# A change to a kernel

A Trainium2 kernel in raw Bass. Each change is traced through the code before it is run; then its result is given, and at the end why.

## The inputs

From the reference program:

~~~python
kernel_name = 'mk_perceiver_d1_seqx_r4_68ec63'
~~~

The reference program's inputs, by name, type and shape:

~~~text
x: float32 [32, 32, 256]
ctx_1024: float32 [32, 257, 256]
mask_Bx1x1xS2_if1: int32 [32, 1, 1, 257]
L0_xattn_Wq: float32 [256, 256]
L0_xattn_bq: float32 [256]
L0_xattn_Wk: float32 [256, 256]
L0_xattn_bk: float32 [256]
L0_xattn_Wv: float32 [256, 256]
L0_xattn_bv: float32 [256]
L0_xattn_Wo: float32 [256, 256]
L0_xattn_bo: float32 [256]
L0_attn_Wq: float32 [256, 256]
L0_attn_Wk: float32 [256, 256]
L0_attn_Wv: float32 [256, 256]
L0_attn_Wo: float32 [256, 256]
L0_attn_bo: float32 [256]
L0_ffn_gate_w: float32 [256, 8]
L0_ffn_w1: float32 [8, 256, 1024]
L0_ffn_w2: float32 [8, 1024, 256]
~~~

## The kernel

This version passes the check below. Parts that the changes do not touch are left out, as marked.

~~~python
from contextlib import ExitStack
import concourse.bass as bass
from concourse import mybir
import numpy as np
ALU = mybir.AluOpType
ACT = mybir.ActivationFunctionType
F32 = mybir.dt.float32
BF16 = mybir.dt.bfloat16
I32 = mybir.dt.int32
X = mybir.AxisListType.X
B, S, D = 32, 32, 256
KEYS = 257
H, DK = 16, 16
E, CAP, HID = 8, 8, 1024
# ... lines 15 to 17 left out
TILES = B // BT
# ... lines 19 to 24 left out
HC = HID // P
NEG = -10000.0
CONSTS = [("ident", P), ("headmask", 8), ("diag", P), ("expand", HG * DK), ("rep", S), ("cos", DK), ("sin", DK),
# ... lines 28 to 34 left out
def tables():
# ... lines 36 to 41 left out
    a["expand"] = (p[:, None] // S == np.arange(HG * DK)[None] // DK)
# ... lines 43 to 45 left out
    a["cos"] = np.repeat(np.cos(ang), 2, axis=1)
    sign = np.where(np.arange(DK) % 2 == 0, -1.0, 1.0)
    a["sin"] = np.repeat(np.sin(ang), 2, axis=1) * sign
# ... lines 49 to 56 left out
    def __init__(self, sem, steps, base=0):
        self.sem, self.n, self.base = sem, len(steps), base
        self.at = {s: k + 1 for k, s in enumerate(steps)}
    def done(self, t, step):
        return t * self.n + (self.base + self.at[step])
# ... lines 62 to 65 left out
def perceiver(nc, a, out):
    ctx = ExitStack()
    with ctx:
# ... lines 69 to 82 left out
        gate = sb("gate", [P, C, E])
# ... lines 84 to 93 left out
        x_all = sb("x_all", [P, TILES, D])
# ... lines 95 to 110 left out
        hT = blocks[:].rearrange("p i (j n) -> p i j n", j=HC)
# ... lines 112 to 122 left out
        x1 = sb("x1", [P, D])
# ... lines 124 to 128 left out
        x2 = sb("x2", [P, D])
        hold = sb("hold", [P, 1])
        xn = sb("xn", [P, D])
# ... lines 132 to 147 left out
        gmx = sb("gmx", [P, 1])
        gex = sb("gex", [P, E])
        gsm = sb("gsm", [P, 1])
        gri = sb("gri", [P, 1])
        gp = sb("gp", [P, E])
        dsp = sb("dsp", [P, E, S])
        cgt = sb("cgt", [P, E, S])
        cge = sb("cge", [P, E, S])
        rank = sb("rank", [P, E])
        sel = sb("sel", [P, E, BT * CAP])
        selw = sb("selw", [P, E, BT * CAP])
        xin = sb("xin", [P, C, E, TILES * BT * CAP])
        selT = sb("selT", [P, TILES, 2, P])
        w1s = [sb(f"w1s{i}", [P, C, HID]) for i in range(2)]
        w2s = [sb(f"w2s{i}", [P, HC, D]) for i in range(2)]
# ... lines 163 to 166 left out
        mbk = [bank(f"mbk{i}") for i in range(2)]
        s_const, s_w, s_x, s_mask = (sem(n) for n in ("s_const", "s_w", "s_x", "s_mask"))
        s_ctx, s_mrow, s_mst = sem("s_ctx"), sem("s_mrow"), sem("s_mst")
        s_w1, s_w2 = ([sem(f"s_w{j}_{i}") for i in range(2)] for j in (1, 2))
# ... lines 171 to 173 left out
        pro_xn = sig("pro_xn", ["xn"])
        pro_xT = sig("pro_xT", ["xT"])
# ... lines 176 to 198 left out
        dve_a = sig("dve_a", ["last", "plus", "norm", "att", "x1"])
        dve_s = sig("dve_s", ["stats", "aggr", "xn", "xT", "cos", "sin0", "sin1", "rope", "scaled", "max", "sub",
                              "sum", "rinv", "probs", "turned", "mask0", "mask1", "sum0", "sum1", "x2", "kept"])
        pool_s = sig("pool_s", ["x1b", "var", "rstd", "kblk0", "kblk1"])
        act_s = sig("act_s", ["v0", "v1", "v2", "v3", "qk", "exp"])
        pe_x = sig("pe_x", ["xT", "qk", "v", "qkT", "scores", "pv", "projected"])
        dve_g = sig("dve_g", ["stats", "aggr", "xn", "xT", "max", "rinv", "p", "spread", "gt", "ge", "gt_m",
                              "ge_m", "both", "rank", "sel", "selw", "xin0", "xin1", "selT"])
        pool_g = sig("pool_g", ["var", "rstd"])
        act_g = sig("act_g", ["exp"])
        pe_g = sig("pe_g", ["xT", "logits", "others", "xin0", "xin1", "selT"])
        EQ = 4
        pe_h = sig("pe_h", [f"h{e}{j}" for e in range(EQ) for j in range(HC // 2)])
        act_h = sig("act_h", [f"h{e}{j}" for e in range(EQ) for j in range(HC // 2)])
# ... lines 213 to 225 left out
        def ring_read(t, s, n):
            u = place[(id(s), n)]
            last, step = uses[u - 2]
            return (last.sem, last.done(t, step)) if u >= 2 else (last.sem, last.whole(t))
# ... lines 230 to 242 left out
        def _(sp):
            sp.dma_start(cst[:], a["consts"]).then_inc(s_const, 16)
            sp.dma_start(mask_i[:], a["mask"]).then_inc(s_mask, 16)
            sp.dma_start(x_all[:], a["x"].rearrange("(t p) d -> p t d", p=P)).then_inc(s_x, 16)
            for dst, n in ((wq, "wq"), (wk, "wk"), (wv, "wv"), (wo, "wo"), (wqkv, "wqkv"), (wo2, "wo2"), (gate, "gate")):
                sp.dma_start(dst[:], a[n].rearrange("(c p) n -> p c n", p=P)).then_inc(s_w, 16)
            sp.dma_start(ctx_last[:], a["ctx_last"].rearrange("(c p) n -> p c n", p=P)).then_inc(s_w, 16)
            sp.dma_start(cols[:], a["cols"].rearrange("p (j c) -> p j c", c=C)).then_inc(s_w, 16)
            for j in range(2):
                sp.dma_start(bo_b[:, j, :], a["bo"][j].partition_broadcast(P)).then_inc(s_w, 16)
            ctx_d = a["ctxT"].rearrange("t (c p) n -> t p c n", p=P)
            def load_tile(t):
                if later(t):
                    sp.wait_ge(pe_v.sem, pe_v.whole(t))
                src = ctx_d[t] if isinstance(t, int) else ctx_d[bass.ds(t, 1)].rearrange("t p c n -> (t p) c n")
                sp.dma_start(ctxT, src).then_inc(s_ctx, 16)
                if later(t):
                    sp.wait_ge(pe_s.sem, pe_s.whole(t))
                sp.dma_start(mrow[0:1, :], terms[bass.ds(t, 1), :]).then_inc(s_mrow, 16)
# ... lines 262 to 269 stand in the diff
            sp.dma_start(a["mask_terms"], mask_b[:]).then_inc(s_mst, 16)
            sp.wait_ge(s_mst, 16)
            sp.wait_ge(pro.sem, pro.done(0, "mrow0"))
            load_tile(0)
            load_expert(0)
            load_expert(1)
            with sp.Fori(1, TILES) as t:
                load_tile(t)
            for e in range(2, E):
                load_expert(e)
            for t in range(TILES):
                sp.wait_ge(dve_f.sem, dve_f.done(t, "f"))
                sp.dma_start(out[t * P:(t + 1) * P, :], fin[:, t % 2, :]).then_inc(s_out[t % 2], 16)
            for i in range(2):
                sp.wait_ge(s_out[i], 16 * TILES // 2)
        @block.tensor
        def _(pe):
# ... lines 287 to 295 left out
            for t in range(TILES):
                pe.wait_ge(pro_xn.sem, pro_xn.done(t, "xn"))
                if t >= 2:
                    pe.wait_ge(pro_xT.sem, pro_xT.done(t - 2, "xT"))
                for c in range(C):
                    m = pe.transpose(mbk[t % 2][:, c * P:(c + 1) * P], xn1[:, t % 2, c * P:(c + 1) * P], ident)
                m.then_inc(pro_t.sem, 1)
                if t % 4 == 3:
                    n = t // 4
                    pe.wait_ge(pro_xT.sem, pro_xT.done(t, "xT"))
# ... lines 306 to 314 left out
            pe.wait_ge(pro_xT.sem, pro_xT.done(TILES - 1, "xT"))
            pe.wait_ge(pro.sem, pro.done(0, "row1"))
            def keys(t, i):
                if later(t) or i >= 2:
                    pe.wait_ge(*ring_read(t, act_k, f"k{i}"))
                c, (o, n) = i // 3, PIECES[i % 3]
                for j in range(C):
                    m = mm(ring_bank(act_k, f"k{i}")[:, 0:n], wk[:, j, c * P:(c + 1) * P], ctxT[:, j, o:o + n],
                           start=(j == 0), stop=(j == C - 1))
                m.then_inc(pe_k.sem, 1)
# ... lines 325 to 353 left out
            def attend(t, p):
                b, c = p // 2, p % 2
                if p == 0:
                    if later(t):
                        pe.wait_ge(dve_a.sem, dve_a.whole(t))
                if p == 4:
                    pe.wait_ge(dve_o.sem, dve_o.done(t, "mask0"))
                pe.wait_ge(turned[p % 2].sem, turned[p % 2].done(t, f"t{p}"))
                pe.wait_ge(dve_v.sem, dve_v.done(t, f"v{b}"))
                for gg in range(2):
                    g = 2 * c + gg
                    for kt in range(KT):
                        m = mm(obk[64 * gg:64 * gg + 64, c * 256 + (b % 2) * P:c * 256 + (b % 2 + 1) * P],
# ... lines 367 to 373 stand in the diff
                for k, r in enumerate((rep_r, rep_p)):
                    for g in range(G):
                        o = k * 256 + (g // 2) * P
# ... lines 377 to 382 stand in the diff
                m.then_inc(pe_e.sem, 1)
            def self_xT(u):
                pe.wait_ge(dve_s.sem, dve_s.done(u, "xn"))
                for c in range(C):
                    m = pe.transpose(mbk[1][:, c * P:(c + 1) * P], xn[:, c * P:(c + 1) * P], ident)
                m.then_inc(pe_x.sem, 1)
            def self_qkv(u):
                pe.wait_ge(dve_s.sem, dve_s.done(u, "xT"))
                for o, n, bk in ((0, 512, mbk[0]), (512, D, mbk[1])):
                    for j in range(C):
                        m = mm(bk[:, 0:n], xT2[:, j, :], wqkv[:, j, o:o + n], start=(j == 0), stop=(j == C - 1))
                    m.then_inc(pe_x.sem, 1)
            def self_qkT(u):
                pe.wait_ge(dve_s.sem, dve_s.done(u, "rope"))
                for j in range(4):
                    m = pe.transpose(mbk[0][:, j * P:(j + 1) * P], rot_a[:, j * P:(j + 1) * P], ident)
                m.then_inc(pe_x.sem, 1)
            def self_scores(u):
                pe.wait_ge(act_s.sem, act_s.done(u, "qk"))
                pe.wait_ge(pool_s.sem, pool_s.done(u, "kblk1"))
                for b in range(BT):
                    for c in range(C):
                        m = mm(mbk[0][S * b:S * b + S, c * 256:(c + 1) * 256], qk2[:, 0, c, S * b:S * b + S],
                               kblk[:, c, b, :], start=True, stop=True)
                m.then_inc(pe_x.sem, 1)
            def self_attend(u):
                pe.wait_ge(dve_s.sem, dve_s.done(u, "turned"))
                pe.wait_ge(act_s.sem, act_s.done(u, "v3"))
                for g in range(G):
                    for b in range(BT):
                        m = mm(mbk[g // 2][64 * (g % 2):64 * (g % 2) + 64, b * P:(b + 1) * P],
                               vz[:, b, g * 64:(g + 1) * 64], pT2[:, g * P:(g + 1) * P], start=True, stop=True)
                m.then_inc(pe_x.sem, 1)
            def self_project(u):
                pe.wait_ge(dve_s.sem, dve_s.done(u, "sum1"))
                for j in range(C):
                    m = mm(mbk[0][:, 0:D], att2[:, j, :], wo2[:, j, :], start=(j == 0), stop=(j == C - 1))
                m.then_inc(pe_x.sem, 1)
            def route_xT(w):
                pe.wait_ge(dve_g.sem, dve_g.done(w, "xn"))
                for c in range(C):
                    m = pe.transpose(mbk[0][:, c * P:(c + 1) * P], xn3[:, c * P:(c + 1) * P], ident)
                m.then_inc(pe_g.sem, 1)
            def route_logits(u, w):
                if u is not None:
                    pe.wait_ge(act_s.sem, act_s.done(u, "v3"))
                pe.wait_ge(dve_g.sem, dve_g.done(w, "xT"))
                for j in range(C):
                    m = mm(mbk[1][:, 0:E], xT3[:, j, :], gate[:, j, :], start=(j == 0), stop=(j == C - 1))
                m.then_inc(pe_g.sem, 1)
            def route_others(w):
                pe.wait_ge(dve_g.sem, dve_g.done(w, "spread"))
                mm(mbk[1][:, 0:E * S], k_("batch_ones"), dsp[:].rearrange("p e s -> p (e s)"),
                   start=True, stop=True).then_inc(pe_g.sem, 1)
            def route_gather(u, w):
                pe.wait_ge(dve_g.sem, dve_g.done(w, "selw"))
                for c in range(C):
                    mm(mbk[1][:, c * 256:(c + 1) * 256], xn3[:, c * P:(c + 1) * P],
                       sel[:].rearrange("p e s -> p (e s)"), start=True, stop=True).then_inc(pe_g.sem, 1)
                if u is not None:
                    pe.wait_ge(dve_s.sem, dve_s.done(u, "scaled"))
                flat = selw[:].rearrange("p e s -> p (e s)")
                for k in range(2):
# ... lines 446 to 497 stand in the diff
            def hidden(r, k, e):
                for j in range(HC // 2):
                    if k:
                        pe.wait_ge(act_h.sem, act_h.done(r, f"h{k - 1}{j}"))
                    for jj in range(2):
                        for c in range(C):
                            o = (2 * j + jj) * P
                            m = mm(hbk[j][:, jj * 256:(jj + 1) * 256], w1s[k % 2][:, c, o:o + P],
                                   xin[:, c, e, :] if isinstance(e, int) else
                                   xin[:, c, bass.ds(e, 1), :].rearrange("p e n -> p (e n)"),
# ... lines 508 to 513 stand in the diff
                else:
                    if later(r):
                        pe.wait_ge(dve_y.sem, dve_y.whole(r))
                for half in range(2):
                    for j in range(HC):
                        m = mm(mbk[k % 2][:, half * D:(half + 1) * D], hT[:, k % 2, j, half * P:(half + 1) * P],
                               w2s[k % 2][:, j, :], start=(j == 0), stop=(j == HC - 1))
# ... lines 521 to 528 stand in the diff
                result(r, EQ - 1)
            with pe.Fori(0, E // EQ) as r:
                experts(r)
            for t in range(TILES):
                pe.wait_ge(dve_y.sem, dve_y.done(1, f"y{EQ - 1}{BT - 1}"))
                if t >= 2:
                    pe.wait_ge(dve_f.sem, dve_f.done(t - 2, "f"))
                for r in range(2):
                    m = mm(mbk[t % 2][:, 0:D], selT[:, t, r, :], ys[:, t, r, :], start=(r == 0), stop=(r == 1))
                m.then_inc(pe_f.sem, 1)
        @block.scalar
        def _(act):
            A = act.activation
            act.wait_ge(s_w, 16 * N_W)
            act.wait_ge(pro.sem, pro.done(0, "bqs"))
            for n in range(2):
                for c in range(C):
                    act.wait_ge(pro_q.sem, pro_q.done(0, f"q{n}{c}"))
                    A(qT[:, c, n * 512:(n + 1) * 512], sbk[c][:], ACT.Identity, bias=bqs[:, c:c + 1],
                      scale=0.25).then_inc(pro_qe.sem, 1)
            def keys(t, i):
                act.wait_ge(pe_k.sem, pe_k.done(t, f"k{i}"))
                c, (o, n) = i // 3, PIECES[i % 3]
                A(kT[:, c, o:o + n], ring_bank(act_k, f"k{i}")[:, 0:n], ACT.Identity,
                  bias=cols[:, 1, c:c + 1]).then_inc(act_k.sem, 1)
            def exps(t, i):
# ... lines 555 to 568 left out
                A(probs[:, p % 2, i % 2, :], sbk[i % 3][:, 0:KEYS], ACT.Exp, bias=nmax[:, i:i + 1],
                  accum_out=rsum[:, g, b:b + 1]).then_inc(act_exp.sem, 1)
            def turn(t, p):
# ... lines 572 to 577 left out
                A(pT[:, p % 2].rearrange("p g n -> p (g n)"), ring_bank(turned[1], f"t{p}")[:], ACT.Copy
                  ).then_inc(turned[1].sem, 1)
            def self_v(u):
                act.wait_ge(pe_x.sem, pe_x.done(u, "v"))
                for b in range(BT):
                    A(vz[S * b:S * b + S, b, :], mbk[1][S * b:S * b + S, 0:D], ACT.Copy).then_inc(act_s.sem, 1)
            def self_qk(u):
                act.wait_ge(pe_x.sem, pe_x.done(u, "qkT"))
                A(qk2[:].rearrange("p k c n -> p (k c n)"), mbk[0][:], ACT.Copy).then_inc(act_s.sem, 1)
            def self_exp(u):
                act.wait_ge(dve_s.sem, dve_s.done(u, "sub"))
                A(ex[:], sc[:], ACT.Exp).then_inc(act_s.sem, 1)
            def body(t, u, w):
# ... lines 591 to 612 stand in the diff
            def experts(r):
                for k in range(EQ):
                    for j in range(HC // 2):
                        act.wait_ge(pe_h.sem, pe_h.done(r, f"h{k}{j}"))
                        A(hT[:, k % 2, 2 * j:2 * j + 2, :].rearrange("p j n -> p (j n)"), hbk[j][:], ACT.Gelu
                          ).then_inc(act_h.sem, 1)
            with act.Fori(0, E // EQ) as r:
                experts(r)
        @block.gpsimd
        def _(pool):
            pool.wait_ge(pro.sem, pro.done(0, "mv"))
# ... lines 624 to 630 left out
            def block_diagonal(dst, src, sig):
                pool.tensor_tensor(dst.rearrange("p b (h q) -> p b h q", h=8),
                                   over(src.rearrange("p (b q) -> p b q", b=BT), 8, 2),
                                   over(over(k_("headmask"), BT, 1), S, 3), ALU.mult).then_inc(sig.sem, 1)
            def queries(t):
                if later(t):
                    pool.wait_ge(pe_s.sem, pe_s.whole(t))
                for c in range(C):
                    src = qT[:, c, bass.ds(t * P, P)]
                    block_diagonal(qblk[:, c], src, pool_q)
            def last(t, i):
                b, g, p = i // G, i % G, i // 2
                pool.wait_ge(act_exp.sem, act_exp.done(t, f"e{i}"))
                if i == 0:
                    if later(t):
                        pool.wait_ge(pe_e.sem, pe_e.whole(t))
                pool.tensor_tensor(rep_p[:, g, b * S:(b + 1) * S], k_("rep"),
                                   probs[:, p % 2, i % 2, KEYS - 1:KEYS].broadcast_to([P, S]), ALU.mult
                                   ).then_inc(pool_last.sem, 1)
            def repeat(t):
                pool.wait_ge(dve_r.sem, dve_r.done(t, "rinv"))
                pool.tensor_tensor(rep_r[:].rearrange("p g (b q) -> p (g b) q", b=BT), over(k_("rep"), G * BT, 1),
# ... lines 653 to 663 stand in the diff
                    pool.wait_ge(dve_s.sem, dve_s.done(u, "aggr"))
# ... lines 665 to 682 stand in the diff
            def step(ins, sig):
                ins.then_inc(sig.sem, 1)
            TT, TS, RED = dve.tensor_tensor, dve.tensor_scalar, dve.tensor_reduce
            dve.wait_ge(s_mask, 16)
            TS(mask_f[:], mask_i[:], 0.0, -3e38, ALU.is_equal, ALU.mult).then_inc(pro.sem, 1)
            dve.wait_ge(pro.sem, pro.done(0, "mask0"))
            TS(mask_b[:], mask_f[:], 4.0, None, ALU.mult).then_inc(pro.sem, 1)
            dve.memset(mrow[:], 0.0).then_inc(pro.sem, 1)
            dve.memset(row0[:], 0.0).then_inc(pro.sem, 1)
            dve.wait_ge(pro.sem, pro.done(0, "row0"))
            dve.memset(row0[0:1, :], 1.0).then_inc(pro.sem, 1)
# ... lines 694 to 696 left out
            TS(bqs[:], cols[:, 0, :], 0.25, None, ALU.mult).then_inc(pro.sem, 1)
            dve.memset(vz[:], 0.0).then_inc(pro.sem, 1)
            dve.wait_ge(s_x, 16)
            for t in range(TILES):
                i = dve.bn_stats(st1[:, t, :], x_all[:, t, :])
# ... lines 702 to 709 left out
            def first_xT(t):
                dve.wait_ge(pro_t.sem, pro_t.done(t, "t"))
                dve.tensor_copy(xT1[:, :, t * P:(t + 1) * P],
                                mbk[t % 2][:, 0:D].rearrange("p (c n) -> p c n", c=C)).then_inc(pro_xT.sem, 1)
            for t in range(TILES):
                if t >= 2:
                    dve.wait_ge(pro_t.sem, pro_t.done(t - 2, "t"))
                TS(xn1[:, t % 2, :], x_all[:, t, :], mv1[:, t, 0:1], rstd1[:, t:t + 1], ALU.subtract, ALU.mult
# ... lines 718 to 724 left out
            dve.wait_ge(pro_xn.sem, pro_xn.done(TILES - 1, "xn"))
            for t in range(TILES):
                TT(x_all[:, t, :], x_all[:, t, :], bo_b[:, 0, :], ALU.add).then_inc(pro_xbo.sem, 1)
# ... lines 728 to 744 left out
                dve.tensor_copy(pT[:, p % 2].rearrange("p g n -> p (g n)"), ring_bank(turned[0], f"t{p}")[:]
                                ).then_inc(turned[0].sem, 1)
            def heads(t, half):
                if half:
                    dve.wait_ge(dve_o.sem, dve_o.done(t, "sum0"))
                else:
                    if later(t):
                        dve.wait_ge(dve_a.sem, dve_a.whole(t))
                dve.wait_ge(pe_o.sem, pe_o.done(t, f"o{4 * half + 3}"))
                TT(masked[:].rearrange("p (m n) -> p m n", m=4), obk[:].rearrange("p (m n) -> p m n", m=4), diag,
                   ALU.mult).then_inc(dve_o.sem, 1)
# ... lines 756 to 762 stand in the diff
                dve.wait_ge(pe_e.sem, pe_e.done(t, "expanded"))
                TT(m8, obk[:, n:2 * n].rearrange("p (cb q) -> p cb q", q=S),
                   over(vlast[:, t].rearrange("p c b -> p (c b)") if isinstance(t, int) else
                        vlast[:, bass.ds(t, 1)].rearrange("p t c b -> p (t c b)"), S, 2), ALU.mult).then_inc(dve_a.sem, 1)
                dve.wait_ge(dve_a.sem, dve_a.done(t, "last"))
                m4 = masked[:, 0:n].rearrange("p (c h n) -> p c h n", c=C, h=2)
                TT(m4, m4, att_u[:].rearrange("p h c n -> p c h n"), ALU.add).then_inc(dve_a.sem, 1)
                dve.wait_ge(dve_a.sem, dve_a.done(t, "plus"))
                TT(masked[:, 0:n], obk[:, 0:n], masked[:, 0:n], ALU.mult).then_inc(dve_a.sem, 1)
# ... lines 772 to 777 stand in the diff
            def norm(sig, t, src, made, at, dst, k, pool_sig):
                dve.wait_ge(made, at)
                dve.bn_stats(st[:, k, :], src).then_inc(sig.sem, 1)
                dve.wait_ge(sig.sem, sig.done(t, "stats"))
                dve.memset(hold[:], 0.0)
                dve.bn_aggr(mv[:, k, :], st[:, k, :]).then_inc(sig.sem, 1)
                dve.wait_ge(pool_sig.sem, pool_sig.done(t, "rstd"))
                dve.wait_ge(sig.sem, sig.done(t, "aggr"))
                TS(dst, src, mv[:, k, 0:1], rstd[:, k:k + 1], ALU.subtract, ALU.mult).then_inc(sig.sem, 1)
            def self_xT(u):
                dve.wait_ge(pe_x.sem, pe_x.done(u, "xT"))
                dve.tensor_copy(xT2[:].rearrange("p c n -> p (c n)"), mbk[1][:, 0:D]).then_inc(dve_s.sem, 1)
            def self_rope(u):
                dve.wait_ge(pe_x.sem, pe_x.done(u, "qk"))
                heads2 = 2 * H
                m = mbk[0][:].rearrange("p (n d) -> p n d", d=DK)
                TT(rot_a[:].rearrange("p (n d) -> p n d", d=DK), m, over(k_("cos"), heads2, 1), ALU.mult
                   ).then_inc(dve_s.sem, 1)
                m2, r2 = (y[:].rearrange("p (n d two) -> p two n d", two=2, d=DK // 2) for y in (mbk[0], rot_b))
                sin2 = k_("sin").rearrange("p (d two) -> p two d", two=2)
                for z in range(2):
                    TT(r2[:, z], m2[:, 1 - z], over(sin2[:, z], heads2, 1), ALU.mult).then_inc(dve_s.sem, 1)
                dve.wait_ge(dve_s.sem, dve_s.done(u, "sin1"))
                TT(rot_a[:], rot_a[:], rot_b[:], ALU.add).then_inc(dve_s.sem, 1)
            def self_softmax_a(u):
                dve.wait_ge(pe_x.sem, pe_x.done(u, "scores"))
                dve.scalar_tensor_tensor(sc[:], mbk[0][:].rearrange("p (h k) -> p h k", h=H), 1.0 / DK,
                                         over(k_("causal"), H, 1), ALU.mult, ALU.add).then_inc(dve_s.sem, 1)
                dve.wait_ge(dve_s.sem, dve_s.done(u, "scaled"))
                RED(mx2[:], sc[:], X, ALU.max).then_inc(dve_s.sem, 1)
                dve.wait_ge(dve_s.sem, dve_s.done(u, "max"))
                TT(sc[:], sc[:], over(mx2[:], S, 2), ALU.subtract).then_inc(dve_s.sem, 1)
            def self_softmax_b(u):
                dve.wait_ge(act_s.sem, act_s.done(u, "exp"))
                RED(sm2[:], ex[:], X, ALU.add).then_inc(dve_s.sem, 1)
                dve.wait_ge(dve_s.sem, dve_s.done(u, "sum"))
                dve.reciprocal(ri2[:], sm2[:]).then_inc(dve_s.sem, 1)
                dve.wait_ge(dve_s.sem, dve_s.done(u, "rinv"))
                TT(pn[:].rearrange("p (h k) -> p h k", h=H), ex[:], over(ri2[:], S, 2), ALU.mult
                   ).then_inc(dve_s.sem, 1)
                dve.wait_ge(dve_s.sem, dve_s.done(u, "probs"))
                dve.transpose(pT2[:], pn[:]).then_inc(dve_s.sem, 1)
            def self_heads(u):
                dve.wait_ge(pe_x.sem, pe_x.done(u, "pv"))
                for c in range(C):
                    TT(masked2[:, c].rearrange("p (b n) -> p b n", b=BT), mbk[c][:].rearrange("p (b n) -> p b n", b=BT),
                       diag, ALU.mult).then_inc(dve_s.sem, 1)
                for c in range(C):
                    dve.wait_ge(dve_s.sem, dve_s.done(u, f"mask{c}"))
                    RED(att2[:, c].rearrange("p (b q) -> p b q", b=BT),
                        masked2[:, c].rearrange("p (b h q) -> p b q h", b=BT, h=HG), X, ALU.add).then_inc(dve_s.sem, 1)
            def self_end(u):
                dve.wait_ge(pe_x.sem, pe_x.done(u, "projected"))
                dve.wait_ge(pool_s.sem, pool_s.done(u, "x1b"))
                TT(x2[:], mbk[0][:, 0:D], x1b[:], ALU.add).then_inc(dve_s.sem, 1)
                dve.wait_ge(dve_s.sem, dve_s.done(u, "x2"))
                dve.tensor_copy(x_all[:, bass.ds(u, 1), :].rearrange("p t n -> p (t n)"), x2[:]).then_inc(dve_s.sem, 1)
            def route_p(w):
                dve.wait_ge(pe_g.sem, pe_g.done(w, "logits"))
                RED(gmx[:], mbk[1][:, 0:E], X, ALU.max, negate=True).then_inc(dve_g.sem, 1)
                dve.wait_ge(act_g.sem, act_g.done(w, "exp"))
                dve.reciprocal(gri[:], gsm[:]).then_inc(dve_g.sem, 1)
                dve.wait_ge(dve_g.sem, dve_g.done(w, "rinv"))
                TS(gp[:], gex[:], gri[:, 0:1], None, ALU.mult).then_inc(dve_g.sem, 1)
                dve.wait_ge(dve_g.sem, dve_g.done(w, "p"))
                TT(dsp[:], over(gp[:], S, 2), over(k_("rep"), E, 1), ALU.mult).then_inc(dve_g.sem, 1)
            def route_rank(w):
                dve.wait_ge(pe_g.sem, pe_g.done(w, "others"))
                m = mbk[1][:, 0:E * S].rearrange("p (e s) -> p e s", e=E)
                TT(cgt[:], m, over(gp[:], S, 2), ALU.is_gt).then_inc(dve_g.sem, 1)
                TT(cge[:], m, over(gp[:], S, 2), ALU.is_ge).then_inc(dve_g.sem, 1)
                dve.wait_ge(dve_g.sem, dve_g.done(w, "gt"))
                TT(cgt[:], cgt[:], over(k_("after"), E, 1), ALU.mult).then_inc(dve_g.sem, 1)
                dve.wait_ge(dve_g.sem, dve_g.done(w, "ge"))
                TT(cge[:], cge[:], over(k_("before"), E, 1), ALU.mult).then_inc(dve_g.sem, 1)
                dve.wait_ge(dve_g.sem, dve_g.done(w, "ge_m"))
                TT(cgt[:], cgt[:], cge[:], ALU.add).then_inc(dve_g.sem, 1)
                dve.wait_ge(dve_g.sem, dve_g.done(w, "both"))
                RED(rank[:], cgt[:], X, ALU.add).then_inc(dve_g.sem, 1)
                dve.wait_ge(dve_g.sem, dve_g.done(w, "rank"))
                TT(sel[:], over(rank[:], BT * CAP, 2), over(k_("code"), E, 1), ALU.is_equal).then_inc(dve_g.sem, 1)
                dve.wait_ge(dve_g.sem, dve_g.done(w, "sel"))
                TT(selw[:], sel[:], over(gp[:], BT * CAP, 2), ALU.mult).then_inc(dve_g.sem, 1)
            def route_keep(w):
                n = BT * CAP
                for c in range(C):
                    dve.wait_ge(pe_g.sem, pe_g.done(w, f"xin{C - 1}"))
                    dve.tensor_copy(xin[:, c, :, bass.ds(w * n, n)],
                                    mbk[1][:, c * 256:(c + 1) * 256].rearrange("p (e s) -> p e s", e=E)
                                    ).then_inc(dve_g.sem, 1)
                dve.wait_ge(pe_g.sem, pe_g.done(w, "selT"))
# ... lines 869 to 918 stand in the diff
                for k in range(EQ):
                    dve.wait_ge(pe_y.sem, pe_y.done(r, f"y{k}"))
                    for q in range(BT):
                        src = mbk[k % 2][S * q:S * q + S, :].rearrange("p (h n) -> p h n", h=2)
                        dst = ys[S * k:S * k + S, q::BT, bass.ds(r, 1), :].rearrange("p h r n -> p h (r n)")
                        dve.tensor_copy(dst, src).then_inc(dve_y.sem, 1)
            with dve.Fori(0, E // EQ) as r:
                experts(r)
            for t in range(TILES):
                dve.wait_ge(pe_f.sem, pe_f.done(t, "f"))
                if t >= 2:
                    dve.wait_ge(s_out[t % 2], 16 * (t // 2))
                TT(fin[:, t % 2, :], mbk[t % 2][:, 0:D], x_all[:, t, :], ALU.add).then_inc(dve_f.sem, 1)
# ... lines 932 to 962 left out
~~~

## The check

Each version is built for the chip and then run in the instruction-level simulator with its race detector on. The run must end, and the outputs must be finite and agree with the reference within bounds. A version can fail by a data race, a semaphore race, a deadlock, NaN or inf, wrong values, a read of memory that it has not written, or a refusal by the build. The simulator fills memory that was never written with NaN and refuses most reads of bytes that still belong to an earlier tile.

## Change 1, to the kernel above

~~~diff
--- before.py
+++ after.py
@@ -262,8 +262,10 @@
             def load_expert(e):
                 w1_d, w2_d = (a[n].rearrange("e (c p) n -> e p c n", p=P) for n in ("w1", "w2"))
                 if e >= 2:
+                    sp.wait_ge(pe_h.sem, (e - 1) * HC // 2)
+                sp.dma_start(w1s[e % 2][:], w1_d[e]).then_inc(s_w1[e % 2], 16)
+                if e >= 2:
                     sp.wait_ge(pe_y.sem, e - 1)
-                sp.dma_start(w1s[e % 2][:], w1_d[e]).then_inc(s_w1[e % 2], 16)
                 sp.dma_start(w2s[e % 2][:], w2_d[e]).then_inc(s_w2[e % 2], 16)
             terms = a["mask_terms"].rearrange("(t b) k -> t (b k)", b=BT)
             sp.wait_ge(pro.sem, pro.done(0, "mask"))
@@ -367,7 +369,7 @@
                                v[:, b, kt, g * 64:(g + 1) * 64], pT[:, p % 2, gg, kt * P:(kt + 1) * P],
                                start=(kt == 0), stop=(kt == KT - 1))
                 m.then_inc(pe_o.sem, 1)
-            def project(t):
+            def expand(t):
                 pe.wait_ge(pool_e.sem, pool_e.done(t, "rep_r"))
                 pe.wait_ge(pool_last.sem, pool_last.done(t, f"l{H - 1}"))
                 pe.wait_ge(dve_o.sem, dve_o.done(t, "mask1"))
@@ -377,6 +379,7 @@
                         m = mm(obk[64 * (g % 2):64 * (g % 2) + 64, o:o + P], k_("expand"), r[:, g, :],
                                start=True, stop=True)
                 m.then_inc(pe_e.sem, 1)
+            def project(t):
                 pe.wait_ge(dve_a.sem, dve_a.done(t, "att"))
                 for j in range(C):
                     m = mm(obk[:, 0:D], att[:, j, :], wo[:, j, :], start=(j == 0), stop=(j == C - 1))
@@ -446,52 +449,63 @@
                     m = pe.transpose(mbk[0][:, k * P:(k + 1) * P], flat[:, k * P:(k + 1) * P], ident)
                 m.then_inc(pe_g.sem, 1)
             def body(t, u, w):
+                if t is not None:
+                    pe.wait_ge(s_ctx, (t + 1) * 16)
+                    keys(t, 0)
+                if u is not None:
+                    attend(u, 7)
+                if t is not None:
+                    keys(t, 1)
                 if w is not None:
                     route_xT(w)
+                if t is not None:
+                    keys(t, 2)
                 if u is not None:
-                    self_xT(u)
+                    expand(u)
                 if t is not None:
-                    pe.wait_ge(s_ctx, (t + 1) * 16)
-                    for i in range(6):
-                        keys(t, i)
+                    keys(t, 3)
+                    keys(t, 4)
+                if u is not None:
+                    project(u)
+                if t is not None:
+                    keys(t, 5)
                     values(t, 0)
-                if u is not None:
-                    if w is not None:
-                        pe.wait_ge(dve_g.sem, dve_g.done(w, "xT"))
-                    self_qkv(u)
-                if w is not None:
-                    route_logits(u, w)
-                if t is not None:
                     pe.wait_ge(s_mrow, (t + 1) * 16)
                     pe.wait_ge(pool_q.sem, pool_q.done(t, f"q{C - 1}"))
                     pe.wait_ge(act_k.sem, act_k.done(t, "k5"))
-                for p in range(10):
+                for p in range(9):
                     if t is not None:
                         if p < 8:
                             scores(t, 2 * p)
                             scores(t, 2 * p + 1)
                             if p % 2 == 0 and p // 2 + 1 < BT:
                                 values(t, p // 2 + 1)
-                        if 1 <= p < 9:
+                        if p >= 1:
                             turn(t, p - 1)
                         if p >= 2:
                             attend(t, p - 2)
                     if u is not None and p == 0:
+                        self_xT(u)
+                    if u is not None and p == 1:
+                        if w is not None:
+                            pe.wait_ge(dve_g.sem, dve_g.done(w, "xT"))
+                        self_qkv(u)
+                    if w is not None and p == 2:
+                        route_logits(u, w)
+                    if u is not None and p == 3:
                         self_qkT(u)
-                    if w is not None and p == 1:
+                    if w is not None and p == 3:
                         route_others(w)
-                    if u is not None and p == 2:
+                    if u is not None and p == 4:
                         self_scores(u)
-                    if w is not None and p == 3:
+                    if w is not None and p == 5:
                         route_gather(u, w)
-                    if u is not None and p == 5:
+                    if u is not None and p == 7:
                         if w is not None:
                             pe.wait_ge(dve_g.sem, dve_g.done(w, "selT"))
                         self_attend(u)
-                    if u is not None and p == 7:
+                    if u is not None and p == 8:
                         self_project(u)
-                if t is not None:
-                    project(t)
             tiles(pe, body)
             hbk = [sbk[0], sbk[1], sbk[2], ring[0]]
             pe.wait_ge(dve_g.sem, dve_g.done(TILES - 1, "selT"))
@@ -508,6 +522,7 @@
                                    start=(c == 0), stop=(c == C - 1))
                     m.then_inc(pe_h.sem, 1)
             def result(r, k):
+                pe.wait_ge(s_w2[k % 2], r * 32 + 16 * (k // 2 + 1))
                 pe.wait_ge(act_h.sem, act_h.done(r, f"h{k}{HC // 2 - 1}"))
                 if k >= 2:
                     pe.wait_ge(dve_y.sem, dve_y.done(r, f"y{k - 2}{BT - 1}"))
@@ -521,8 +536,7 @@
                 m.then_inc(pe_y.sem, 1)
             def experts(r):
                 for k in range(EQ):
-                    for s in (s_w1, s_w2):
-                        pe.wait_ge(s[k % 2], r * 32 + 16 * (k // 2 + 1))
+                    pe.wait_ge(s_w1[k % 2], r * 32 + 16 * (k // 2 + 1))
                     hidden(r, k, r * EQ + k)
                     if k:
                         result(r, k - 1)
@@ -591,22 +605,22 @@
                 if t is not None:
                     for i in range(6):
                         keys(t, i)
-                if u is not None:
-                    self_v(u)
-                if w is not None:
-                    act.wait_ge(dve_g.sem, dve_g.done(w, "max"))
-                    A(gex[:], mbk[1][:, 0:E], ACT.Exp, bias=gmx[:, 0:1],
-                      accum_out=gsm[:, 0:1]).then_inc(act_g.sem, 1)
-                for p in range(10):
+                for p in range(9):
                     if t is not None:
                         if p < 8:
                             exps(t, 2 * p)
                             exps(t, 2 * p + 1)
-                        if p >= 1 and (p - 1) % 2 == 1 and p - 1 < 8:
+                        if p >= 1 and p % 2 == 0:
                             turn(t, p - 1)
-                    if u is not None and p == 0:
+                    if u is not None and p == 2:
+                        self_v(u)
+                    if w is not None and p == 3:
+                        act.wait_ge(dve_g.sem, dve_g.done(w, "max"))
+                        A(gex[:], mbk[1][:, 0:E], ACT.Exp, bias=gmx[:, 0:1],
+                          accum_out=gsm[:, 0:1]).then_inc(act_g.sem, 1)
+                    if u is not None and p == 4:
                         self_qk(u)
-                    if u is not None and p == 3:
+                    if u is not None and p == 6:
                         self_exp(u)
             tiles(act, body)
             hbk = [sbk[0], sbk[1], sbk[2], ring[0]]
@@ -653,11 +667,15 @@
                                    over(rinv[:].rearrange("p g b -> p (g b)"), S, 2), ALU.mult
                                    ).then_inc(pool_e.sem, 1)
             def body(t, u, w):
+                if u is not None:
+                    repeat(u)
                 if w is not None:
                     pool.wait_ge(dve_g.sem, dve_g.done(w, "aggr"))
                     pool.tensor_tensor(ve[:, 1:2], mv[:, 1, 1:2], eps[:, 0:1], ALU.add).then_inc(pool_g.sem, 1)
                     pool.wait_ge(pool_g.sem, pool_g.done(w, "var"))
                     pool.tensor_tensor(rstd[:, 1:2], ve[:, 1:2], mhalf[:, 0:1], ALU.pow).then_inc(pool_g.sem, 1)
+                if t is not None:
+                    queries(t)
                 if u is not None:
                     pool.wait_ge(dve_a.sem, dve_a.done(u, "x1"))
                     pool.tensor_tensor(x1b[:], x1[:], bo_b[:, 1, :], ALU.add).then_inc(pool_s.sem, 1)
@@ -665,18 +683,14 @@
                     pool.tensor_tensor(ve[:, 0:1], mv[:, 0, 1:2], eps[:, 0:1], ALU.add).then_inc(pool_s.sem, 1)
                     pool.wait_ge(pool_s.sem, pool_s.done(u, "var"))
                     pool.tensor_tensor(rstd[:, 0:1], ve[:, 0:1], mhalf[:, 0:1], ALU.pow).then_inc(pool_s.sem, 1)
-                if t is not None:
-                    queries(t)
                 for p in range(8):
-                    if u is not None and p == 1:
+                    if t is not None:
+                        last(t, 2 * p)
+                        last(t, 2 * p + 1)
+                    if u is not None and p == 4:
                         pool.wait_ge(act_s.sem, act_s.done(u, "qk"))
                         for c in range(C):
                             block_diagonal(kblk[:, c], qk2[:, 1, c, :], pool_s)
-                    if t is not None:
-                        last(t, 2 * p)
-                        last(t, 2 * p + 1)
-                if t is not None:
-                    repeat(t)
             tiles(pool, body)
         @block.vector
         def _(dve):
@@ -756,7 +770,7 @@
                 dve.wait_ge(dve_o.sem, dve_o.done(t, f"mask{half}"))
                 RED(att_u[:, half].rearrange("p c (b q) -> p (c b) q", b=2),
                     masked[:].rearrange("p (m h q) -> p m q h", m=4, h=HG), X, ALU.add).then_inc(dve_o.sem, 1)
-            def cross_end(t):
+            def cross_att(t):
                 n = 2 * P
                 m8 = masked[:, 0:n].rearrange("p (cb q) -> p cb q", q=S)
                 dve.wait_ge(dve_o.sem, dve_o.done(t, "sum1"))
@@ -772,6 +786,7 @@
                 dve.wait_ge(dve_a.sem, dve_a.done(t, "norm"))
                 TT(att[:], masked[:, 0:n].rearrange("p (c n) -> p c n", c=C), over(cols[:, 2, :], P, 2), ALU.add
                    ).then_inc(dve_a.sem, 1)
+            def cross_x1(t):
                 dve.wait_ge(pe_e.sem, pe_e.done(t, "projected"))
                 TT(x1[:], obk[:, 0:D], x_all[:, t, :] if isinstance(t, int) else
                    x_all[:, bass.ds(t, 1), :].rearrange("p t n -> p (t n)"), ALU.add).then_inc(dve_a.sem, 1)
@@ -869,50 +884,51 @@
                 dve.tensor_copy(selT[:, bass.ds(w, 1)].rearrange("p t k n -> p (t k n)"), mbk[0][:, 0:2 * P]
                                 ).then_inc(dve_g.sem, 1)
             def body(t, u, w):
+                if u is not None:
+                    heads(u, 1)
                 if w is not None:
                     norm(dve_g, w, x2[:], dve_s.sem, dve_s.done(w, "x2"), xn3[:], 1, pool_g)
                 if u is not None:
-                    norm(dve_s, u, x1[:], dve_a.sem, dve_a.done(u, "x1"), xn[:], 0, pool_s)
+                    cross_att(u)
                 if w is not None:
                     dve.wait_ge(pe_g.sem, pe_g.done(w, "xT"))
                     dve.tensor_copy(xT3[:].rearrange("p c n -> p (c n)"), mbk[0][:, 0:D]).then_inc(dve_g.sem, 1)
                 if u is not None:
-                    self_xT(u)
+                    cross_x1(u)
+                    norm(dve_s, u, x1[:], dve_a.sem, dve_a.done(u, "x1"), xn[:], 0, pool_s)
                 if t is not None:
                     values(t, 0)
-                if u is not None:
-                    self_rope(u)
-                if w is not None:
-                    route_p(w)
-                for p in range(10):
+                for p in range(9):
                     if t is not None:
                         if p < 8:
                             maxima(t, 2 * p)
                             maxima(t, 2 * p + 1)
                             if p % 2 == 0 and p // 2 + 1 < BT:
                                 values(t, p // 2 + 1)
-                        if p >= 1 and (p - 1) % 2 == 0 and p - 1 < 8:
+                        if p >= 1 and p % 2 == 1:
                             turn(t, p - 1)
                         if p == 6:
                             heads(t, 0)
                         if p == 8:
                             dve.wait_ge(act_exp.sem, act_exp.done(t, f"e{H - 1}"))
                             dve.reciprocal(rinv[:], rsum[:]).then_inc(dve_r.sem, 1)
+                    if u is not None and p == 0:
+                        self_xT(u)
+                    if u is not None and p == 2:
+                        self_rope(u)
                     if w is not None and p == 2:
+                        route_p(w)
+                    if w is not None and p == 4:
                         route_rank(w)
-                    if u is not None and p == 3:
+                    if u is not None and p == 5:
                         self_softmax_a(u)
-                    if w is not None and p == 4:
+                    if w is not None and p == 6:
                         route_keep(w)
-                    if u is not None and p == 4:
+                    if u is not None and p == 6:
                         self_softmax_b(u)
-                    if u is not None and p == 6:
+                    if u is not None and p == 8:
                         self_heads(u)
-                    if u is not None and p == 8:
                         self_end(u)
-                if t is not None:
-                    heads(t, 1)
-                    cross_end(t)
             tiles(dve, body)
             dve.memset(hold[:], 0.0).then_inc(dve_y.sem, dve_y.base)
             def experts(r):
~~~

### Trace

1. Hunks in order.
 - SP `load_expert`: `w1s` reload now waits on `pe_h`, `w2s` on `pe_y`.
 - PE: `project` is split into `expand` and `project` (`obk`, `pe_e`).
 - PE `body`: `attend(u, 7)`, `expand(u)` and `project(u)` move into the next body among the keys. The self and route steps on `mbk[0]`/`mbk[1]`, apart from `route_xT`, spread over p = 0..8.
 - PE `result`/`experts`: the `s_w2` wait moves to `result`.
 - ACT `body`: `self_v` at p=2, the `gex` exponential at p=3, `self_qk` at p=4, `self_exp` at p=6.
 - Pool `body`: `repeat(u)` first, `queries(t)` before the x1b work, kblk at p=4 after `last`.
 - DVE: `cross_end` is split into `cross_att` and `cross_x1`. `heads(u, 1)` opens the body; `self_xT` p=0, `self_rope` and `route_p` p=2, `route_rank` p=4, softmax_a p=5, `route_keep` and softmax_b p=6, `self_heads` and `self_end` p=8.

2. Expert loads. With HC=8, each expert adds 4 to `pe_h`. `(e - 1) * HC // 2` gives 4 for e=2 and 28 for e=8-1+1. The last real e is 7, giving 24, so that figure of 28 is corrected to 24. For e=2, value 4 means expert 0's hidden matmuls are complete, the only readers of `w1s[0]`. `w2s` keeps `pe_y` >= e-1. `result(r, k)` waits `r * 32 + 16 * (k // 2 + 1)` on `s_w2[k % 2]`: for r=1, k=3 that is 64, the fourth load into slot 1. Both buffers are covered.

3. `obk` across bodies. Does `attend(u, 7)` collide with anything? It writes columns 384..511; DVE `heads(u, 1)` waits `o7` before reading. PE leaves `obk` alone until `expand(u)`, which waits `mask1`. `cross_att` waits `expanded`, and `project` waits `att`. `cross_x1` waits `projected`, and `attend(t, 0)` waits `dve_a.whole(t)`, which includes x1(u). Every handover of this bank has a wait.

4. `rep_r`, `rep_p`, `rinv`. `repeat(u)` waits rinv(u), made by DVE at p=8 of the previous body. The previous `last(u, 0)` already waited `pe_e.whole(u)`, so `rep_r` of tile u-1 was read. `last(t, 0)` waits `pe_e.whole(t)`, met by `expand(u)` and `project(u)` ahead of the PE loop. The next `reciprocal` into `rinv` follows `cross_att(u)`, whose `expanded` wait implies `rep_r` is done.

5. `v` and `pT`. DVE `values(t, 0)` now follows `heads(u, 1)`, which waited o7(u), so `v` of tile u has been read. `pT[:, 1]` is rewritten by ACT only after PE's own turn 1 of tile t. The Trainium skill's TensorE page says matmuls start and complete in program order, so attend(u, 7) has finished by then. The inner waits of `turn` are left out.

6. Head of the body, for a middle trip t=2, u=1, w=0.
 - PE: keys 0, attend(1,7), keys 1, `route_xT(0)` (needs xn(0)), keys 2, expand(1), keys 3-4, project(1), keys 5, values 0.
 - DVE: heads(1,1), norm for w=0, cross_att(1), xT3 copy, cross_x1(1), norm for u=1, values(2,0).
 - Pool: repeat(1), rstd for w, queries(2), x1b(1), rstd for u.
 - ACT: keys 0..5.
 Each wait points at something its producer issues earlier, so the loop is entered.

7. Loop p=0 and p=1.
 - PE p=0: scores 0,1, values 1, `self_xT(1)`, for which xn(1) exists. DVE p=0: maxima 0,1, values 1, `self_xT`. ACT p=0: exps 0,1.
 - PE p=1: scores 2,3, turn 0, `self_qkv`. DVE p=1: maxima 2,3, turn 0. ACT p=1: exps 2,3.
 All advance.

8. Loop p=2.
 - PE: scores 4,5, values 2, turn 1, attend 0, `route_logits(1, 0)`, which waits v3(1).
 - ACT: exps 4,5, turn 1, `self_v(1)`, giving v0..v3. PE can therefore pass and logits(0) is produced.
 - DVE: maxima 4,5, values 2, `self_rope(1)`, `route_p(0)`.
 `route_p` waits logits(0), writes `gmx` (max), then executes `dve.wait_ge(act_g.sem, act_g.done(w, "exp"))`.

9. Who raises `act_g` exp(0)? ACT does so under `if w is not None and p == 3:`, placed after `exps(t, 6)` and `exps(t, 7)` of that same trip. `exps(2, 6)` uses `bias=nmax[:, i:i+1]` with i=6.

10. Where does column 6 of `nmax` come from? DVE's `maxima(t, 2 * p)` at p=3. The bodies of `maxima` and the first lines of `exps` are left out. However, the exponential takes its bias from a per-score column, and the passing version has no race, so exps(t, 6) must wait for maxima(t, 6).

11. Could maxima 6 be issued earlier? DVE's printed loop calls only `maxima(t, 2 * p)` and `maxima(t, 2 * p + 1)`, so index 6 appears at p=3 only. DVE is stopped inside `route_p` at p=2. ACT is stopped at exps 6 of p=3, before the `gex` instruction. The cycle: DVE p=2 waits act_g exp(0); ACT p=3 waits maxima 6; maxima 6 stands behind DVE's p=2 wait. Each queue issues in program order, so no timing escapes it.

12. Was this closed before? The removed lines ran `route_p(w)` on DVE before the loop and the `gex` step on ACT before the loop, so no exps stood between. The placements p=2 and p=3 are new.

13. First occurrence. Bodies without a w (the first tiles) skip both steps. Any body with both t and w present meets the cycle, on its first trip. A body with t None has no exps and passes.

14. Remaining places. PE p=3: `self_qkT` needs rope(1), issued on DVE before `route_p`; `route_others` needs spread, which lies behind the stuck wait. Pool's kblk wait for qk(u) at p=4 is served by ACT p=4 and would be fine alone. DVE softmax_a p=5 after PE scores p=4, ACT exp p=6 after sub p=5, and DVE softmax_b p=6 after ACT p=6 exps 12,13 (maxima 12,13 issued earlier in that trip) are consistent. `self_attend` at p=7 needs turned and selT from DVE p=6, also consistent.

15. Weighing. Memory handovers are covered by printed waits where these are visible. The DVE p=2 / ACT p=3 cycle is certain on every schedule once a tile t runs with a w. The forecast is that the run stops there with DVE, ACT and then PE waiting for ever.

Verdict before the run: it deadlocks (chance of passing: 3 in 100).

### Result

The version deadlocked.

~~~text
DeadlockException: Deadlock detected!
simulate(): machine quiescent with 17 timeline(s) still parked — deadlock:
  Core 0: DVE waits for ACT, ACT waits for DVE.
  The program has branches, so an instruction said to be still to come may never run.
  Core 0: DVE is stuck at I-2471 (Reciprocal, kernel.py:854): act_g (Sem147) is 0 and must be >= 1. ACT I-1645 (Activation, kernel.py:619) would add 1, but comes 5 instructions after I-1632, where ACT is stuck; 2 more instructions would add to it.
  Core 0: ACT is stuck at I-1632 (EventSemaphore, just before kernel.py:583): dve_max (Sem129) is 38 and must be >= 39. DVE I-2414 (TensorReduce, kernel.py:751) adds 1 on each pass of its loop, and DVE is stuck in that loop at I-2471; 15 more instructions would add to it.
  Core 0: PE is stuck at I-840 (Matmult, kernel.py:438): dve_g (Sem145) is 5 and must be >= 8. DVE I-2327 (BNStats, kernel.py:795) adds 1 on each pass of its loop, and DVE is stuck in that loop at I-2471; 56 more instructions would add to i
~~~

## Trying a fix

Steps 9 to 11 found this cycle. DVE I-2471, the `gri` reciprocal in `route_p`, needs act_g at 1; ACT I-1645 supplies it, five instructions behind I-1632, which needs dve_max at 39. The `gex` step needs the same trip as `route_p`, p=2.

~~~diff
--- before.py
+++ after.py
@@ -615,5 +615,5 @@
                     if u is not None and p == 2:
                         self_v(u)
-                    if w is not None and p == 3:
+                    if w is not None and p == 2:
                         act.wait_ge(dve_g.sem, dve_g.done(w, "max"))
                         A(gex[:], mbk[1][:, 0:E], ACT.Exp, bias=gmx[:, 0:1],
~~~

At p=2 `self_v` still precedes `gex`, so PE can issue the logits, DVE writes `gmx`, and ACT answers before exps 6. `spread` is then made before PE asks for it at p=3. No signal changes its count or order. The later placements pair up on paper; the remaining risk is a hazard in left-out lines of `exps`, `turn` or `values`, hidden so far because the run stopped early. Chance of passing: 88 in 100.

The patched version passed the check.

The run confirms that moving only the `gex` step breaks the cycle; the patched version was not run on a chip. The patch cures the fault and gives up the one-trip offset between maximum and exponential. "needs the same trip as `route_p`, p=2" is too strong: in the printed order the `gex` step at the head of ACT's p=3, ahead of `exps(t, 6)`, also breaks the cycle, and so does `route_p(w)` moved to DVE's p=3. "before PE asks for it" is not guaranteed: PE may wait first, harmlessly.

## Why change 1 failed

The rule comes from the code and the result: each engine's stream runs in order, so a wait blocks everything behind it. Before the change the `gex` exponential and `route_p(w)` both stood ahead of the p loop, so no score of the same tile lay between the maximum and its answer.

A chip would likely hang too (not run): the Trainium skill's page on debugging hangs lists unsatisfiable semaphore waits as a cause.

The trace in hindsight. The forecast was right, and steps 8 to 11 decided it. The result confirms the stop at tile 2 with w=0, the trip chosen in step 6, and step 14's remark that spread "lies behind the stuck wait". The 28 in step 2 was corrected there to 24. Step 10 rested on left-out lines, inferring the wait in `exps` from the `nmax` bias; the message's `dve_max` wait settles it. Step 13's claim that a body with t None passes was not reached in the failing run. The memory handovers of steps 3 to 5 ran there only up to the body of tile 2, but the patched version keeps their lines unchanged and passed; step 5 left the inner waits of `turn` open.

To carry over. When steps of several engines are spread over trips of a software-pipelined loop, check for each wait that its producer's instruction does not stand behind work that needs something the waiting engine issues only after that wait, in the same trip or a later one. Put the producer ahead of that work, or the wait behind what that work needs; where a helper both signals a partner and waits for its answer, splitting it is another way.
